# A change to a kernel

A Trainium2 kernel in raw Bass. Each change is traced through the code before it is run; then its result is given, and at the end why.

## The inputs

The reference program's inputs, by name, type and shape:

~~~text
x: float32 [50000, 128]
src: int32 [25000]
dst: int32 [25000]
edge_attr3_4x1: float32 [25000, 4, 1]
edge_attr_70: float32 [25000, 70]
L0_gnn_Wf: float32 [449, 128]
L0_gnn_bf: float32 [128]
L0_gnn_Wq: float32 [128, 128]
L0_gnn_Wk: float32 [128, 128]
L0_gnn_Wa: float32 [128, 1]
L0_gnn_Wu: float32 [128, 128]
L0_gnn_bu: float32 [128]
~~~

## The kernel

This version passes the check below. Parts that the changes do not touch are left out, as marked.

~~~python
from contextlib import ExitStack
import struct
import concourse.bass as bass
from concourse import mybir
F32 = mybir.dt.float32
I32 = mybir.dt.int32
ALU = mybir.AluOpType
ACT = mybir.ActivationFunctionType
N = 50000
E = 25000
D = 128
H = 4
HF = D // H
EF = 65
AF = 70
EPS = 1e-5
Q = 4
ST = Q * 128
NS = -(-E // ST)
LASTP = (E - (NS - 1) * ST) // Q
LP0 = LASTP // 16 * 16
assert LASTP * Q == E - (NS - 1) * ST
W = 264
FZ, FA, FE, FX = 1, 129, 130, 134
FAR = W - 1
NPT = 6
C = 392
M = 128 * C
B = 8
NB = C // B
SN = 512
EP, EC = 125, 200
MID = (N - 1) / 2
BIAS = 255.5
PAD_ID = 2 * E
PAD = struct.unpack("f", struct.pack("I", int(N - MID + BIAS) << 16 | PAD_ID))[0]
FAR_OFF = float(1 << 20)
FLIPS = {k: 2 if k == 9 else 1 for k in range(1, 17)}
EARLY = [(k, j) for k in range(1, 10) for j in range(k - 1, -1, -1)]
PER_STEP = 9
TURN0 = len(EARLY) // PER_STEP
TURNS = 14
SORT_STEPS = TURN0 + TURNS
AHEAD = 3
DECODE = SORT_STEPS - AHEAD
SORT2 = DECODE + 3
SPREAD = SORT2 + SORT_STEPS
LATE = SPREAD + 2
FAR_STEPS = 8
DR = 3
DC = N // 128 // DR
DMAIN = DC * DR * 128
DREST = N - DMAIN
DSLOTS = 44
def sort_before(k):
    return 1 + sum(FLIPS[i] + 2 * i + (2 if i >= 10 else 0) for i in range(1, k))
SORTED = sort_before(17)
def sort_at(k):
    return k * (k - 1) // 2 % 2
def turn_at(q):
    k = 10 + q // 2
    n = sort_before(k) + FLIPS[k]
    if q % 2 == 0:
        return k, sort_at(k), n
    return k, (sort_at(k) + 1 + k - 9) % 2, n + 1 + 2 * (k - 9)
def build(nc, x, src, dst, e_in, ea_in, Wf, bf, Wq, Wk, Wa, Wu, bu, out):
    rows_e = nc.dram_tensor("rows_e", (2 * E + 8, W), F32).ap()
    pairs = rows_e[0:2 * E, :].rearrange("(e r) w -> e (r w)", r=2)
    sorted_d = nc.dram_tensor("sorted_d", (128 * SN,), F32).ap()
    far_d = nc.dram_tensor("far_d", (128 * SN,), F32).ap()
    x1s = nc.dram_tensor("x1s", (M, D), F32).ap()
    da_d = nc.dram_tensor("da_d", (M, D + 1), F32).ap()
    res_d = nc.dram_tensor("res_d", (M, D), F32).ap()
    u = [nc.dram_tensor(f"u{i}", (M, D), F32).ap() for i in range(3)]
    total = [nc.dram_tensor(f"total{i}", (M, D), F32).ap() for i in range(2)]
    with ExitStack() as ctx:
        def sb(name, shape, dt=F32, stage=None):
            return (stage or ctx).enter_context(nc.sbuf_tensor(name, shape, dt))
        def sem(name):
            return ctx.enter_context(nc.semaphore(name))
        psum = ctx.enter_context(nc.psum_tensor("psum", [128, 4096], F32))
        bank = [psum[:, i * 512:(i + 1) * 512] for i in range(8)]
# ... lines 83 to 111 left out
        after = sb("after", [128, 128], F32, held)
# ... lines 113 to 179 left out
        def attr_count(s):
            return (s // 4 + 1) * 16 + (16 if s == NS - 1 else 0)
        def put_count(i):
            return sum(32 if s == NS - 1 else 16 for s in range(i, NS, NPT))
# ... lines 184 to 314 left out
                def turn(n, q):
                    k, a, count = turn_at(q)
                    pe.wait_ge(srt_set[n], count)
                    for i in range(4):
                        c = slice(i * 128, (i + 1) * 128)
                        t = pe.transpose(side[:, c], srt[a][:, c], ident[:, :])
                    t.then_inc(srt_turned[n], 1)
# ... lines 322 to 382 left out
                def copy_sorted(n, q):
                    k, a, count = turn_at(q)
                    act.wait_ge(srt_turned[n], q + 1)
                    act.copy(srt[1 - a][:, :], side[:, :]).then_inc(srt_set[n], 1)
# ... lines 387 to 390 left out
                def attention(s):
                    act.wait_ge(masked_set, s + 1)
                    act.activation(pt[s % NPT][:, :, 0, FA], masked[:, :], ACT.Tanh).then_inc(att_set, 1)
                    act.wait_ge(att_set, s + 1)
                    if s >= 1:
                        act.wait_ge(msg_w_set, s)
                    act.activation(exp_att[:, :], pt[s % NPT][:, :, 0, FA], ACT.Exp).then_inc(exp_set, 1)
# ... lines 398 to 454 left out
                def weights():
                    v.wait_ge(w_in, 96)
                    v.wait_ge(w_t, 1)
                    v.tensor_copy(wqk_t[:, 0, :], side[:, 0:128]).then_inc(w_tc, 1)
                    v.tensor_scalar(wqk_t[:, 1, :], side[:, 128:256], wa[:, 0:1], float(D) ** -0.5,
                                    ALU.mult, ALU.mult).then_inc(w_tc, 1)
                    v.tensor_tensor(w_src[:, 0, :], w_raw[:, 0, :], w_raw[:, 2, :], ALU.add).then_inc(w_set, 1)
                    v.tensor_tensor(w_dst[:, :], w_raw[:, 1, :], w_raw[:, 2, :], ALU.subtract).then_inc(w_set, 1)
                    v.wait_ge(w_m, 1)
                    v.tensor_copy(w_src[:, 1, :], side[:, 256:384]).then_inc(w_set, 1)
# ... lines 465 to 479 left out
                def compare(n, a, s, count):
                    v.wait_ge(srt_set[n], count)
                    lo, hi = (srt[a][:, :].rearrange("p (g t s) -> p g t s", t=2, s=s)[:, :, i, :] for i in range(2))
                    lo_out, hi_out = (srt[1 - a][:, :].rearrange("p (g t s) -> p g t s", t=2, s=s)[:, :, i, :]
                                      for i in range(2))
                    v.tensor_tensor(lo_out, lo, hi, ALU.min).then_inc(srt_set[n], 1)
                    v.tensor_tensor(hi_out, lo, hi, ALU.max).then_inc(srt_set[n], 1)
# ... lines 487 to 504 left out
                def message_weights(s):
                    v.wait_ge(exp_set, s + 1)
                    if s >= 2:
                        v.wait_ge(z_set, s - 1)
                    v.tensor_tensor(w_msg[s % 2][:, :], exp_att[:, :], mask[s % 2][:, :], ALU.mult
                                    ).then_inc(msg_w_set, 1)
# ... lines 511 to 602 left out
                def far_ends():
                    v.wait_ge(srt_set[1], SORTED)
                    v.tensor_scalar(row_bits[:, :], srt[0][:, :].bitcast(I32), 0xFFFF, None, ALU.bitwise_and
                                    ).then_inc(far_set, 1)
                    v.wait_ge(far_set, 1)
                    rows, two = (a[:, :].rearrange("p (c w) -> p c w", w=2) for a in (row_bits, far_pair))
                    for i in range(2):
                        v.tensor_copy(two[:, :, i], rows[:, :, 1 - i]).then_inc(far_set, 1)
# ... lines 611 to 657 left out
        inv = sb("inv", [128, C, H])
        cont_in = sb("cont_in", [128, C])
        inv_first = sb("inv_first", [128, H])
        cross_sum = sb("cross_sum", [128, D])
        far_row = sb("far_row", [128, C], I32)
        out_idx = sb("out_idx", [128, C], I32)
        fix_idx = sb("fix_idx", [128, 1], I32)
        goes_on = [sb(f"goes_on{i}", [128, B * D]) for i in range(2)]
        last_z = sb("last_z", [128, D + 1])
        cross = sb("cross", [128, D])
        rows_g = sb("rows_g", [128, D + 1])
        x_a = sb("x_a", [128, D])
        res1 = sb("res1", [128, D])
# ... lines 671 to 679 left out
        res = [sb(f"new_res{i}", [128, B, D]) for i in range(3)]
# ... lines 681 to 684 left out
        NG = 5
# ... lines 686 to 699 left out
        NP = NB + 1
        def wide(b):
            return B if b < NB - 1 else B // 2
        def first(b):
            return min(b * B, C - B) if b < NB else C - B // 2
        def halves(b):
            return sum(wide(k) // 4 for k in range(b + 1))
        def rows_landed(b):
            return (len(range(b % NG, NS, NPT)) * Q * 2 + times(b, NG) * B - (B - wide(b))) * 16
        def da_stored(b):
            return put_count(b % 3) + times(b, 3) * 16
# ... lines 711 to 715 left out
        f_carried, f_rows, f_dec, f_sum, f_turned, f_turned_sb, f_mm, f_norm, f_new, f_out, f_log = (
            sem("f_" + n) for n in ("carried", "rows", "dec", "sum", "turned", "turned_sb", "mm", "norm", "new", "out",
                                    "log"))
        cont_set, wt_set, last_done, far_row_set, idx_set = (
            sem("n_" + n) for n in ("cont_set", "wt_set", "last_done", "far_row_set", "idx_set"))
        def times(b, n):
            return b // n + 1
        def sorted_rows(t, b, w=D):
            return t[0:M, :].rearrange("(p c) f -> p c f", c=C)[:, first(b):first(b) + wide(b), 0:w]
        def z_view(b):
            return z_psum[b % 2][:, 0:D * wide(b)].rearrange("p (f j) -> p f j", j=wide(b))
        def own_sync(sp):
            for b in range(NP + 2):
                if b < NP:
                    sp.wait_ge(s_da, b + 1)
                    sp.dma_start(sorted_rows(da_d, b, D + 1), da[b % 3][:, 0:wide(b), :]).then_inc(put_out[b % 3], 16)
                if b >= 2:
                    k = b - 2
                    sp.wait_ge(s_normed, k + 1)
                    sp.dma_start(sorted_rows(x1s, k), normed[k % 3][:, 0:wide(k), :]).then_inc(x1_out[k % 3], 16)
# ... lines 736 to 754 left out
            def update(b):
                if b >= 1:
                    pe.wait_ge(s_res, b)
                for i in range(wide(b) // 4):
                    pe.matmul(new_psum[:, i * 512:(i + 1) * 512], first_row[:, :],
                              bu8[:, 0:4, :].rearrange("p j f -> p (j f)"), start=True, stop=False)
                pe.wait_ge(s_turned_sb, halves(b))
                for j in range(wide(b)):
                    t = pe.matmul(new_psum[:, j * D:(j + 1) * D], xa_t[b % 2][:, j * 128:(j + 1) * 128], wu[:, :],
                                  start=False, stop=(j % 4 == 3))
                t.then_inc(s_mm, 1)
# ... lines 766 to 789 left out
            def pattern(b):
                if b == 0:
                    act.wait_ge(cont_set, 2)
                if b >= 2:
                    act.wait_ge(s_run, b - 1)
                act.copy(goes_on[b % 2][:, 0:D * wide(b)].rearrange("p (f j) -> p f j", j=wide(b)),
                         cont_in[:, first(b):first(b) + wide(b)].unsqueeze(1).to_broadcast([128, D, wide(b)])).then_inc(s_on, 1)
            def copy_rows(b):
                act.wait_ge(x_in[b % NG], rows_landed(b))
                if b >= 2:
                    act.wait_ge(s_da, b - 1)
                act.copy(z_view(b), gs[b % NG][:, 0:wide(b), FZ:FZ + D].rearrange("p j f -> p f j")).then_inc(s_copied, 1)
            def root(b):
                act.wait_ge(s_mv, b + 1)
                act.activation(log_v[b % 2][:, 0:wide(b)], mv[b % 3][:, 0:wide(b), 1], ACT.Ln, bias=eps_t[:, 0:1]).then_inc(s_log, 1)
                act.wait_ge(s_log, b + 1)
                act.activation(rstd[b % 3][:, 0:wide(b)], log_v[b % 2][:, 0:wide(b)], ACT.Exp, scale=-0.5).then_inc(s_rstd, 1)
# ... lines 807 to 854 left out
        def own_vector(v):
# ... lines 856 to 859 left out
            def new_rows(b):
                v.wait_ge(s_mm, b + 1)
                if b >= 3:
                    v.wait_ge(s_normed, b - 2)
                v.tensor_tensor(res[b % 3][:, 0:wide(b), :], gs[b % NG][:, 0:wide(b), FX:FX + D],
                                new_psum[:, 0:wide(b) * D].rearrange("p (j f) -> p j f", f=D), ALU.add).then_inc(s_res, 1)
                v.wait_ge(s_res, b + 1)
                for j in range(wide(b)):
                    t = v.bn_stats(stats[:, j, :], res[b % 3][:, j, :])
                t.then_inc(s_stat, 1)
                v.wait_ge(s_stat, b + 1)
                for j in range(wide(b)):
                    t = v.bn_aggr(mv[b % 3][:, j, :], stats[:, j, :])
                t.then_inc(s_mv, 1)
# ... lines 874 to 954 left out
            for h in range(H):
                v.tensor_tensor_reduce(tail_junk[:, h, :], e_sum[:, h, :], is_end[:, :], 1.0, 0.0, ALU.mult, ALU.add,
                                       inv_first[:, h:h + 1]).then_inc(wt_set, 1)
            v.memset(cross_sum[:, :], 0.0)
            v.tensor_tensor(skip[:, :], not_last[:, :], is_end[:, :], ALU.max).then_inc(idx_set, 1)
            v.wait_ge(idx_set, 1)
            v.scalar_tensor_tensor(out_idx[:, :], skip[:, :], FAR_OFF, keyf[:, :], ALU.mult, ALU.add).then_inc(idx_set, 1)
# ... lines 962 to 966 left out
        flat = [t[:, :, :].rearrange("p j f -> p (j f)") for t in gs]
        gx = [flat[i][:, 0:B * D] for i in range(4)]
        tail_of = [flat[i][:, B * W - B * D:B * W].rearrange("p (j f) -> p j f", j=B) for i in range(NG)]
        xp = tail_of[0:3]
        tp = [*tail_of[3:5], flat[4][:, 0:B * D].rearrange("p (j f) -> p j f", j=B)]
        us = [t[:, :, :].rearrange("p j f -> p (j f)")[:, 0:B * D].rearrange("p (j f) -> p j f", j=B) for t in da]
        tn = [sb(f"tn{i}", [128, B, D]) for i in range(3)]
        z_all = z_psum[0]
        shared = bank[7].rearrange("p (j f) -> p j f", f=D)
        carry = bank[6][:, 0:D]
        d_turned_psum = bank[5][:, 128:512]
        d_new_psum = bank[6][:, 128:512]
# ... lines 979 to 987 left out
        def d_landed(k):
            return attr_count(NS - 1 - (NS - 1 - k) % 4) + times(k, 4) * 16
# ... lines 990 to 993 left out
        def d_shape(k):
            return (DREST, 1) if k == DC else (128, DR)
        def d_rows(a, k):
            if k == DC:
                return a[DMAIN:N, :].rearrange("(p r) f -> p r f", r=1)
            return a[0:DMAIN, :].rearrange("(p c r) f -> p c r f", p=128, r=DR)[:, k, :, :]
        def d_load(sp, k):
            if 0 <= k <= DC:
                P, RR = d_shape(k)
                if k >= 4:
                    sp.wait_ge(d_res_set, k - 3)
                sp.dma_start(d_x[k % 4][0:P, 0:RR, :], d_rows(x, k)).then_inc(attr_in[k % 4], 16)
        def d_store(sp, k):
            if 0 <= k <= DC:
                P, RR = d_shape(k)
                sp.wait_ge(d_normed_set, k + 1)
                sp.dma_start(d_rows(out, k), d_normed[k % 4][0:P, 0:RR, :]).then_inc(d_out[k % 4], 16)
        def d_tensor(pe, k):
            if k > DC:
                return
            P, RR = d_shape(k)
# ... lines 1015 to 1031 left out
        def d_scalar(act, k):
            if k <= DC:
                P, RR = d_shape(k)
# ... lines 1035 to 1038 left out
            if 2 <= k <= DC + 2:
                n = k - 2
                P, RR = d_shape(n)
# ... lines 1042 to 1047 left out
            if 3 <= k <= DC + 3:
                n = k - 3
                P, RR = d_shape(n)
# ... lines 1051 to 1057 left out
        def d_vector(v, k):
            if 2 <= k <= DC + 2:
                n = k - 2
                P, RR = d_shape(n)
                v.wait_ge(d_rstd_set, n + 1)
                v.scalar_tensor_tensor(d_shift[n % 3][0:P, 0:RR], d_mv[n % 3][0:P, 0:RR, 0], -1.0,
                                       d_rstd[n % 3][0:P, 0:RR], ALU.mult, ALU.mult).then_inc(d_shift_set, 1)
            if 1 <= k <= DC + 1:
                n = k - 1
                P, RR = d_shape(n)
                v.wait_ge(d_mm, n + 1)
                if n >= 3:
                    v.wait_ge(d_normed_set, n - 2)
                v.tensor_tensor(d_res[n % 3][0:P, 0:RR, :], d_x[n % 4][0:P, 0:RR, :],
                                d_new_psum[0:P, 0:RR * D].rearrange("p (r f) -> p r f", f=D), ALU.add
                                ).then_inc(d_res_set, 1)
                v.wait_ge(d_res_set, n + 1)
                for r in range(RR):
                    t = v.bn_stats(d_stats[0:P, r, :], d_res[n % 3][0:P, r, :])
                t.then_inc(d_stat, 1)
                v.wait_ge(d_stat, n + 1)
                for r in range(RR):
                    t = v.bn_aggr(d_mv[n % 3][0:P, r, :], d_stats[0:P, r, :])
                t.then_inc(d_mv_set, 1)
        xp_in = [sem(f"o_xp_in{i}") for i in range(3)]
        def res_stored(k):
            return times(NP - 1 - (NP - 1 - k) % 3, 3) * 16 + times(k, 3) * 16
        put_rows = [sem(f"o_put_rows{i}") for i in range(3)]
        o_res, o_stat, o_mv, o_log, o_rstd, o_shift, o_normed = (
            sem("o_" + n) for n in ("res", "stat", "mv", "log", "rstd", "shift", "normed"))
        def o_root(act, k):
            act.wait_ge(o_mv, k + 1)
            act.activation(log_v[k % 2][:, :], mv[k % 3][:, :, 1], ACT.Ln, bias=eps_t[:, 0:1]).then_inc(o_log, 1)
            act.wait_ge(o_log, k + 1)
            act.activation(rstd[k % 3][:, :], log_v[k % 2][:, :], ACT.Exp, scale=-0.5).then_inc(o_rstd, 1)
        def o_scale(act, k):
            act.wait_ge(o_shift, k + 1)
            if k >= 3:
                act.wait_ge(put_rows[k % 3], times(k - 3, 3) * B * 16)
            for j in range(B):
                t = act.activation(normed[k % 3][:, j, :], res[k % 3][:, j, :], ACT.Identity,
                                   bias=shift[k % 3][:, j:j + 1], scale=rstd[k % 3][:, j:j + 1])
            t.then_inc(o_normed, 1)
        def o_shifts(v, k):
            v.wait_ge(o_rstd, k + 1)
            v.scalar_tensor_tensor(shift[k % 3][:, :], mv[k % 3][:, :, 0], -1.0, rstd[k % 3][:, :],
                                   ALU.mult, ALU.mult).then_inc(o_shift, 1)
        def o_rows(v, k):
            v.wait_ge(xp_in[k % 3], times(k, 3) * 16)
            v.wait_ge(tn_set, (2 * NB + k + 1) * 2)
            if k >= 3:
                v.wait_ge(o_normed, k - 2)
                v.wait_ge(x1_out[k % 3], res_stored(k - 3))
            v.scalar_tensor_tensor(res[k % 3][:, :, :], xp[k % 3], 2.0, tn[k % 3][:, :, :], ALU.mult, ALU.add
                                   ).then_inc(o_res, 1)
            v.wait_ge(o_res, k + 1)
            for j in range(B):
                t = v.bn_stats(stats[:, j, :], res[k % 3][:, j, :])
            t.then_inc(o_stat, 1)
            v.wait_ge(o_stat, k + 1)
            for j in range(B):
                t = v.bn_aggr(mv[k % 3][:, j, :], stats[:, j, :])
            t.then_inc(o_mv, 1)
        def o_put(g, bound, k):
            g.wait_ge(o_normed, k + 1)
            for j in range(B):
                c = k * B + j
                g.indirect_dma_start(out[:, :], bass.IndirectOffsetOnAxis(ap=out_idx[:, c:c + 1], axis=0),
                                     normed[k % 3][:, j, :], None, bounds_check=bound, oob_is_err=False
                                     ).then_inc(put_rows[k % 3], 16)
        PIECES = [(b, 0, B) for b in range(NB - 1)] + [(NB - 1, 0, B // 2), (NB - 1, B // 2, B)]
        NPC = len(PIECES)
        RUNS = 2 * NPC - 1
        g_in = [sem(f"h_g_in{i}") for i in range(4)]
        t_in = [sem(f"h_t_in{i}") for i in range(3)]
        u_out = [sem(f"h_u_out{i}") for i in range(3)]
        t_out = [sem(f"h_t_out{i}") for i in range(3)]
        (g_part, z_part, us_part, u_part_out) = (
            sem("h_" + n) for n in ("g_part", "z_part", "us_part", "u_part_out"))
        (z_set, run_set, us_set, shared_set, tn_set, last_kept, carried, x_set, x_out, on_set) = (
            sem("h_" + n) for n in ("z_set", "run_set", "us_set", "shared_set", "tn_set",
                                    "last_kept", "carried", "x_set", "x_out", "on_set"))
        def hop(h):
            source = x1s if h == 0 else u[h - 1]
            share = (1.0, 0.5, 1.0 / 6, 1.0 / 24)[h]
            so_far = (None, u[0], total[0], total[1])[h]
            target = (None, total[0], total[1], None)[h]
            def dense_at(b):
                if h < 3 and 1 <= b <= (DC + 4 - 2 * DSLOTS if h == 2 else DSLOTS):
                    return h * DSLOTS + b - 1
                return None
            done = h * NB
            t0 = (h - 1) * NB
            def slot(b, m, n):
                return n * ((NB - 1 - b % m) // m + 1) + b // m
            def rows(t, b):
                return t[0:M, :].rearrange("(p c) f -> p c f", c=C)[:, b * B:(b + 1) * B, :]
            def outs(i, n):
                return slot(i, 3, n + 1) * 16
            def by_head(t):
                return t.rearrange("p j (h f) -> p j h f", h=H)
            def per_head(w):
                return w.unsqueeze(3).to_broadcast([128, w.shape[1], H, HF])
            def half(t, i):
                return t.rearrange("p (j t) f -> p j t f", t=2)[:, :, i, :]
            def landed(b):
                n = (slot(b, 4, h) + 1) * B * 16
                return n - (h + (b == NB - 1)) * B // 2 * 16 if b % 4 == (NB - 1) % 4 else n
            def gxv(i):
                return gx[i].rearrange("p (j f) -> p j f", j=B)
            def hop_sync(sp):
                if h == 1:
                    sp.wait_ge(x_out, 16)
                elif h:
                    for i in range(3):
                        sp.wait_ge(t_out[i], outs(i, h - 2))
                for b in range(NB + 1):
                    if h and b < NB:
                        if h > 1 or b >= 3:
                            sp.wait_ge(tn_set, (t0 + b - 2) * 2)
                        sp.dma_start(tp[b % 3], rows(so_far, b)).then_inc(t_in[b % 3], 16)
                        if h == 3:
                            if b >= 3:
                                sp.wait_ge(o_res, b - 2)
                            sp.dma_start(xp[b % 3], rows(x1s, b)).then_inc(xp_in[b % 3], 16)
                    if dense_at(b) is not None:
                        d_load(sp, dense_at(b) + 1)
                    if h == 3 and b >= 1:
                        sp.wait_ge(o_res, b)
                        sp.dma_start(rows(res_d, b - 1), res[(b - 1) % 3][:, :, :]).then_inc(x1_out[(b - 1) % 3], 16)
                    if dense_at(b) is not None:
                        d_store(sp, dense_at(b) - 4)
                    if h == 2 and b == DC + 5 - 2 * DSLOTS:
                        d_store(sp, DC)
                    if h < 3 and b >= 1:
                        k = b - 1
                        def total_out(n):
                            sp.wait_ge(tn_set, (t0 + n + 1) * 2)
                            sp.dma_start(rows(target, n), tn[n % 3][:, :, :]).then_inc(t_out[n % 3], 16)
                        cs = slice(0, B)
                        if k == NB - 1:
                            cs = slice(B // 2, B)
                            sp.wait_ge(us_part, h + 1)
                            sp.dma_start(rows(u[h], k)[:, 0:B // 2, :], us[k % 3][:, 0:B // 2, :]
                                         ).then_inc(u_part_out, 16)
                        sp.wait_ge(us_set, done + k + 1)
                        sp.dma_start(rows(u[h], k)[:, cs, :], us[k % 3][:, cs, :]).then_inc(u_out[k % 3], 16)
                        if h and k < NB - 2:
                            total_out(k)
                        if h and k == NB - 1:
                            sp.wait_ge(x_out, (h + 1) * 16)
                            total_out(k - 1)
                            total_out(k)
            def hop_gpsimd(g):
                bound = g.to_reg(N - 1) if h == 3 else None
                if h == 0:
                    g.wait_ge(far_row_set, 1)
                if h == 3:
                    for i in range(4):
                        g.wait_ge(d_out[(DC - i) % 4], times(DC - i, 4) * 16)
                    g.wait_ge(idx_set, 4)
                for b in range(NB):
                    if b >= 4:
                        g.wait_ge(z_set, done + b - 3)
                    for j in range(B):
                        c = b * B + j
                        g.indirect_dma_start(gx[b % 4][:, j * D:(j + 1) * D], None, source[:, :],
                                             bass.IndirectOffsetOnAxis(ap=far_row[:, c:c + 1], axis=0)
                                             ).then_inc(g_part if C - B <= c < C - B // 2 else g_in[b % 4], 16)
                    if h == 3 and b >= 4:
                        o_put(g, bound, b - 4)
                if h < 3:
                    for i in range(3):
                        g.wait_ge(u_out[i], outs(i, h))
                    g.wait_ge(u_part_out, h * 16 + 16)
                    g.wait_ge(x_set, 2 * h + 1)
                    g.indirect_dma_start(u[h][0:M, :], bass.IndirectOffsetOnAxis(ap=first_idx[:, 0:1], axis=0),
                                         cross[:, :], None, compute_op=ALU.add).then_inc(x_out, 16)
                    g.wait_ge(x_out, h * 16 + 16)
                else:
                    o_put(g, bound, NB - 4)
                    o_put(g, bound, NB - 3)
                    for i in range(3):
                        g.wait_ge(x1_out[(NB - 1 - i) % 3], res_stored(NB - 1 - i))
                    g.indirect_dma_start(rows_g[:, 0:D], None, res_d[:, :], bass.IndirectOffsetOnAxis(
                        ap=first_idx[:, 0:1], axis=0)).then_inc(f_rows, 16)
                    o_put(g, bound, NB - 2)
                    o_put(g, bound, NB - 1)
                    g.wait_ge(f_new, 2)
                    g.indirect_dma_start(out[:, :], bass.IndirectOffsetOnAxis(ap=fix_idx[:, 0:1], axis=0),
                                         new1[:, :], None, bounds_check=bound, oob_is_err=False).then_inc(f_out, 16)
                    for i in range(3):
                        g.wait_ge(put_rows[(NB - 1 - i) % 3], times(NB - 1 - i, 3) * B * 16)
                    g.wait_ge(f_out, 32)
            def hop_tensor(pe):
                for b in range(NB):
                    if dense_at(b) is not None:
                        d_tensor(pe, dense_at(b))
                pe.wait_ge(last_kept, (h + 1) * NPC)
                pe.matmul(carry, chain[:, :], last_z[:, 0:D], start=True, stop=True).then_inc(carried, 1)
            def summed_up(i, n):
                return n * RUNS + 1 + 2 * i
            def hop_scalar(act):
                def spread(i):
                    b, c0, c1 = PIECES[i]
                    if h == 0 and i == 0:
                        act.wait_ge(cont_set, 3)
                    if i >= 2:
                        act.wait_ge(run_set, summed_up(i - 2, h))
                    elif h:
                        act.wait_ge(run_set, summed_up(NPC - 2 + i, h - 1))
                    n = c1 - c0
                    act.copy(goes_on[i % 2][:, 0:n * D].rearrange("p (f j) -> p f j", j=n),
                             cont_in[:, b * B + c0:b * B + c1].unsqueeze(1).to_broadcast([128, D, n])
                             ).then_inc(on_set, 1)
                spread(0)
                for b in range(NB):
# ... lines 1275 to 1277 left out
                        spread(b + 1)
                    if b == NB - 2:
                        spread(b + 2)
                    if h and b < NB - 1:
                        act.wait_ge(us_set, done + b + 1)
                        for i in range(2):
                            if b or i:
                                act.wait_ge(tn_set, (t0 + b) * 2 + i)
                            act.mul(shared, half(us[b % 3], i), share).then_inc(shared_set, 1)
                    if h == 3:
                        if b >= 1:
                            o_root(act, b - 1)
                        if b >= 2:
                            o_scale(act, b - 2)
                if h == 3:
                    o_root(act, NB - 1)
                    o_scale(act, NB - 2)
                    o_scale(act, NB - 1)
                    act.wait_ge(f_norm, 7)
                    act.activation(log_v1[:, :], mv1[:, 1:2], ACT.Ln, bias=eps_t[:, 0:1]).then_inc(f_log, 1)
                    act.wait_ge(f_log, 3)
                    act.activation(rstd1[:, :], log_v1[:, :], ACT.Exp, scale=-0.5).then_inc(f_log, 1)
                    act.wait_ge(f_norm, 8)
                    act.activation(new1[:, :], res1[:, :], ACT.Identity, bias=shift1[:, 0:1], scale=rstd1[:, 0:1]
                                   ).then_inc(f_new, 1)
            def hop_vector(v):
                def room_for_total(b):
                    v.wait_ge(t_in[b % 3], slot(b, 3, h - 1) * 16 + 16)
                    if h == 2 or h == 1 and b >= 3 or h == 3 and b < 3:
                        v.wait_ge(t_out[b % 3], slot(b, 3, h - 1) * 16)
                def add_total(b, i):
                    if i == 0:
                        room_for_total(b)
                    v.wait_ge(shared_set, ((h - 1) * (NB - 1) + b) * 2 + i + 1)
                    v.tensor_tensor(half(tn[b % 3][:, :, :], i), shared, half(tp[b % 3], i), ALU.add
                                    ).then_inc(tn_set, 1)
                def piece(i):
                    b, c0, c1 = PIECES[i]
                    z = z_all[:, 0:(c1 - c0) * D]
                    return b, c0, c1, z, z.rearrange("p (f j) -> p f j", j=c1 - c0)
                def weigh(i):
                    b, c0, c1, z, zf = piece(i)
                    if h or i:
                        v.wait_ge(last_kept, h * NPC + i)
                        if i == NPC - 1:
                            v.wait_ge(us_part, h + 1)
                        else:
                            v.wait_ge(us_set, done + b)
                    return v.tensor_tensor(zf.rearrange("p (h f) j -> p j h f", h=H),
                                           by_head(gxv(b % 4)[:, c0:c1, 0:D]),
                                           per_head(wt_rest[:, c0:c1, :] if b == NB - 1 else wt[:, b * B + c0:b * B + c1, :]), ALU.mult)
                def go_on(i):
                    b, c0, c1, z, zf = piece(i)
                    if i == 0:
                        return
                    v.wait_ge(last_kept, h * NPC + i)
                    c = b * B + c0
                    v.scalar_tensor_tensor(zf[:, :, 0], last_z[:, 0:D], cont[:, c:c + 1], zf[:, :, 0],
                                           ALU.mult, ALU.add).then_inc(run_set, 1)
                def add_up_runs(i):
                    b, c0, c1, z, zf = piece(i)
                    if i:
                        v.wait_ge(run_set, summed_up(i, h) - 1)
                    v.wait_ge(on_set, h * NPC + i + 1)
                    v.tensor_tensor_scan(z, goes_on[i % 2][:, 0:(c1 - c0) * D], z, 0.0, ALU.mult, ALU.add
                                         ).then_inc(run_set, 1)
                def keep_last(i):
                    b, c0, c1, z, zf = piece(i)
                    v.wait_ge(run_set, summed_up(i, h))
                    v.tensor_copy(last_z[:, 0:D], zf[:, :, c1 - c0 - 1]).then_inc(last_kept, 1)
                def divide(i):
                    b, c0, c1, z, zf = piece(i)
                    return v.tensor_tensor(by_head(us[b % 3][:, c0:c1, :]), zf.rearrange("p (h f) j -> p j h f", h=H),
                                           per_head(inv[:, b * B + c0:b * B + c1, :]), ALU.mult)
                for b in range(NB - 1):
                    v.wait_ge(g_in[b % 4], landed(b))
                    weigh(b).then_inc(z_set, 1)
                    if h and b >= 1:
                        add_total(b - 1, 0)
                    v.wait_ge(z_set, done + b + 1)
                    go_on(b)
                    if h and b >= 1:
                        add_total(b - 1, 1)
                    add_up_runs(b)
                    keep_last(b)
                    if h < 3 and b >= 3:
                        v.wait_ge(u_out[b % 3], slot(b, 3, h) * 16)
                    if h and b >= 3:
                        v.wait_ge(shared_set, ((h - 1) * (NB - 1) + b - 2) * 2)
                    divide(b).then_inc(us_set, 1)
                    if dense_at(b) is not None:
                        d_vector(v, dense_at(b))
                    if h == 3 and b >= 2:
# ... lines 1371 to 1373 left out
                b, m, i = NB - 1, B // 2, NPC - 2
                v.wait_ge(g_part, (h + 1) * m * 16)
                weigh(i).then_inc(z_part, 1)
                if h == 3:
                    add_total(b - 1, 0)
                    add_total(b - 1, 1)
                    room_for_total(b)
                v.wait_ge(z_part, h + 1)
                go_on(i)
                add_up_runs(i)
                keep_last(i)
                if h < 3:
                    v.wait_ge(u_out[b % 3], slot(b, 3, h) * 16)
                if h:
                    v.wait_ge(shared_set, ((h - 1) * (NB - 1) + b - 2) * 2)
                divide(i).then_inc(us_part, 1)
                if h == 3:
                    v.wait_ge(us_part, h + 1)
                    v.scalar_tensor_tensor(tn[b % 3][:, 0:m, :], us[b % 3][:, 0:m, :], share, tp[b % 3][:, 0:m, :],
                                           ALU.mult, ALU.add)
                if h == 3:
                    o_shifts(v, b - 2)
                    o_rows(v, b - 1)
                v.wait_ge(g_in[b % 4], landed(b))
                weigh(i + 1).then_inc(z_set, 1)
                v.wait_ge(z_set, done + b + 1)
                go_on(i + 1)
                add_up_runs(i + 1)
                keep_last(i + 1)
                divide(i + 1).then_inc(us_set, 1)
                if h == 3:
                    v.wait_ge(us_set, done + b + 1)
                    v.scalar_tensor_tensor(tn[b % 3][:, m:B, :], us[b % 3][:, m:B, :], share, tp[b % 3][:, m:B, :],
                                           ALU.mult, ALU.add).then_inc(tn_set, 2)
                if h == 3:
                    o_shifts(v, b - 1)
                    o_rows(v, b)
                v.wait_ge(carried, h + 1)
                v.tensor_tensor(cross[:, :].rearrange("p (h f) -> p h f", h=H),
                                carry.rearrange("p (h f) -> p h f", h=H),
                                inv_first[:, :].unsqueeze(2).to_broadcast([128, H, HF]), ALU.mult
                                ).then_inc(x_set, 1)
                if h:
                    v.wait_ge(x_set, 2 * h)
                    v.scalar_tensor_tensor(cross_sum[:, :], cross[:, :], share, cross_sum[:, :], ALU.mult, ALU.add
                                           ).then_inc(x_set, 1)
                if 1 <= h <= 2:
                    add_total(b - 1, 0)
                    add_total(b - 1, 1)
                    room_for_total(b)
                    v.wait_ge(us_set, done + b + 1)
                    v.scalar_tensor_tensor(tn[b % 3][:, :, :], us[b % 3], share, tp[b % 3], ALU.mult, ALU.add
                                           ).then_inc(tn_set, 2)
                if h == 3:
                    o_shifts(v, b)
                    v.wait_ge(f_rows, 32)
                    v.wait_ge(x_set, 7)
                    v.wait_ge(o_normed, NB)
                    v.tensor_tensor(res1[:, :], rows_g[:, 0:D], cross_sum[:, :], ALU.add).then_inc(f_norm, 1)
                    v.wait_ge(f_norm, 5)
                    v.bn_stats(stats1[:, :], res1[:, :]).then_inc(f_norm, 1)
                    v.wait_ge(f_norm, 6)
                    v.bn_aggr(mv1[:, :], stats1[:, :]).then_inc(f_norm, 1)
                    v.wait_ge(f_log, 4)
                    v.scalar_tensor_tensor(shift1[:, :], mv1[:, 0:1], -1.0, rstd1[:, :], ALU.mult, ALU.mult
                                           ).then_inc(f_norm, 1)
            return hop_sync, hop_gpsimd, hop_tensor, hop_scalar, hop_vector
        hops = [hop(h) for h in range(4)]
        with nc.Block(no_gpsimd_drain=True) as block:
            @block.sync
            def _(sp):
                own_sync(sp)
                d_load(sp, 0)
                for hop_of in hops:
                    hop_of[0](sp)
            @block.gpsimd
            def _(g):
                own_gpsimd(g)
                for hop_of in hops:
                    hop_of[1](g)
            @block.scalar
            def _(act):
                own_scalar(act)
                for hop_of in hops:
                    hop_of[3](act)
            @block.vector
            def _(v):
                own_vector(v)
                for hop_of in hops:
                    hop_of[4](v)
            @block.tensor
            def _(pe):
                own_tensor(pe)
                for hop_of in hops:
                    hop_of[2](pe)
_INS = ['x', 'src', 'dst', 'edge_attr3_4x1', 'edge_attr_70', 'L0_gnn_Wf', 'L0_gnn_bf', 'L0_gnn_Wq', 'L0_gnn_Wk',
        'L0_gnn_Wa', 'L0_gnn_Wu', 'L0_gnn_bu']
def kernel(**inputs):
# ... lines 1472 to 1477 left out
    for name in _INS:
        a = _np.ascontiguousarray(inputs[name])
        arrays[f"in_{name}_dram"] = a
        args.append(nc.dram_tensor(f"in_{name}_dram", a.shape, _mybir.dt.from_np(a.dtype), kind="ExternalInput").ap())
    args.append(nc.dram_tensor("out_0_dram", (N, D), _mybir.dt.float32, kind="ExternalOutput").ap())
# ... lines 1483 to 1486 left out
~~~

## The check

Each version is built for the chip and then run in the instruction-level simulator with its race detector on. The run must end, and the outputs must be finite and agree with the reference within bounds. A version can fail by a data race, a semaphore race, a deadlock, NaN or inf, wrong values, a read of memory that it has not written, or a refusal by the build. The simulator fills memory that was never written with NaN and refuses most reads of bytes that still belong to an earlier tile.

## Change 1, to the kernel above

~~~diff
--- before.py
+++ after.py
@@ -72,7 +72,6 @@
     da_d = nc.dram_tensor("da_d", (M, D + 1), F32).ap()
     res_d = nc.dram_tensor("res_d", (M, D), F32).ap()
     u = [nc.dram_tensor(f"u{i}", (M, D), F32).ap() for i in range(3)]
-    total = [nc.dram_tensor(f"total{i}", (M, D), F32).ap() for i in range(2)]
     with ExitStack() as ctx:
         def sb(name, shape, dt=F32, stage=None):
             return (stage or ctx).enter_context(nc.sbuf_tensor(name, shape, dt))
@@ -658,7 +657,6 @@
         inv = sb("inv", [128, C, H])
         cont_in = sb("cont_in", [128, C])
         inv_first = sb("inv_first", [128, H])
-        cross_sum = sb("cross_sum", [128, D])
         far_row = sb("far_row", [128, C], I32)
         out_idx = sb("out_idx", [128, C], I32)
         fix_idx = sb("fix_idx", [128, 1], I32)
@@ -955,7 +953,6 @@
             for h in range(H):
                 v.tensor_tensor_reduce(tail_junk[:, h, :], e_sum[:, h, :], is_end[:, :], 1.0, 0.0, ALU.mult, ALU.add,
                                        inv_first[:, h:h + 1]).then_inc(wt_set, 1)
-            v.memset(cross_sum[:, :], 0.0)
             v.tensor_tensor(skip[:, :], not_last[:, :], is_end[:, :], ALU.max).then_inc(idx_set, 1)
             v.wait_ge(idx_set, 1)
             v.scalar_tensor_tensor(out_idx[:, :], skip[:, :], FAR_OFF, keyf[:, :], ALU.mult, ALU.add).then_inc(idx_set, 1)
@@ -968,11 +965,8 @@
         gx = [flat[i][:, 0:B * D] for i in range(4)]
         tail_of = [flat[i][:, B * W - B * D:B * W].rearrange("p (j f) -> p j f", j=B) for i in range(NG)]
         xp = tail_of[0:3]
-        tp = [*tail_of[3:5], flat[4][:, 0:B * D].rearrange("p (j f) -> p j f", j=B)]
         us = [t[:, :, :].rearrange("p j f -> p (j f)")[:, 0:B * D].rearrange("p (j f) -> p j f", j=B) for t in da]
-        tn = [sb(f"tn{i}", [128, B, D]) for i in range(3)]
         z_all = z_psum[0]
-        shared = bank[7].rearrange("p (j f) -> p j f", f=D)
         carry = bank[6][:, 0:D]
         d_turned_psum = bank[5][:, 128:512]
         d_new_psum = bank[6][:, 128:512]
@@ -1103,12 +1097,12 @@
             v.scalar_tensor_tensor(shift[k % 3][:, :], mv[k % 3][:, :, 0], -1.0, rstd[k % 3][:, :],
                                    ALU.mult, ALU.mult).then_inc(o_shift, 1)
         def o_rows(v, k):
-            v.wait_ge(xp_in[k % 3], times(k, 3) * 16)
-            v.wait_ge(tn_set, (2 * NB + k + 1) * 2)
+            v.wait_ge(xp_in[k % 3], (3 * len(range(k % 3, NB, 3)) + times(k, 3)) * 16)
+            v.wait_ge(us_set, 3 * NB + k + 1)
             if k >= 3:
                 v.wait_ge(o_normed, k - 2)
                 v.wait_ge(x1_out[k % 3], res_stored(k - 3))
-            v.scalar_tensor_tensor(res[k % 3][:, :, :], xp[k % 3], 2.0, tn[k % 3][:, :, :], ALU.mult, ALU.add
+            v.scalar_tensor_tensor(res[k % 3][:, :, :], xp[k % 3], 2.0, us[k % 3], ALU.mult, ALU.add
                                    ).then_inc(o_res, 1)
             v.wait_ge(o_res, k + 1)
             for j in range(B):
@@ -1129,25 +1123,20 @@
         NPC = len(PIECES)
         RUNS = 2 * NPC - 1
         g_in = [sem(f"h_g_in{i}") for i in range(4)]
-        t_in = [sem(f"h_t_in{i}") for i in range(3)]
         u_out = [sem(f"h_u_out{i}") for i in range(3)]
-        t_out = [sem(f"h_t_out{i}") for i in range(3)]
         (g_part, z_part, us_part, u_part_out) = (
             sem("h_" + n) for n in ("g_part", "z_part", "us_part", "u_part_out"))
-        (z_set, run_set, us_set, shared_set, tn_set, last_kept, carried, x_set, x_out, on_set) = (
-            sem("h_" + n) for n in ("z_set", "run_set", "us_set", "shared_set", "tn_set",
+        (z_set, run_set, us_set, div_set, last_kept, carried, x_set, x_out, on_set) = (
+            sem("h_" + n) for n in ("z_set", "run_set", "us_set", "div_set",
                                     "last_kept", "carried", "x_set", "x_out", "on_set"))
         def hop(h):
             source = x1s if h == 0 else u[h - 1]
-            share = (1.0, 0.5, 1.0 / 6, 1.0 / 24)[h]
-            so_far = (None, u[0], total[0], total[1])[h]
-            target = (None, total[0], total[1], None)[h]
+            factor = (0.25, 1.0 / 3, 0.5, 1.0)[h]
             def dense_at(b):
                 if h < 3 and 1 <= b <= (DC + 4 - 2 * DSLOTS if h == 2 else DSLOTS):
                     return h * DSLOTS + b - 1
                 return None
             done = h * NB
-            t0 = (h - 1) * NB
             def slot(b, m, n):
                 return n * ((NB - 1 - b % m) // m + 1) + b // m
             def rows(t, b):
@@ -1158,28 +1147,21 @@
                 return t.rearrange("p j (h f) -> p j h f", h=H)
             def per_head(w):
                 return w.unsqueeze(3).to_broadcast([128, w.shape[1], H, HF])
-            def half(t, i):
-                return t.rearrange("p (j t) f -> p j t f", t=2)[:, :, i, :]
             def landed(b):
                 n = (slot(b, 4, h) + 1) * B * 16
                 return n - (h + (b == NB - 1)) * B // 2 * 16 if b % 4 == (NB - 1) % 4 else n
             def gxv(i):
                 return gx[i].rearrange("p (j f) -> p j f", j=B)
             def hop_sync(sp):
-                if h == 1:
-                    sp.wait_ge(x_out, 16)
-                elif h:
-                    for i in range(3):
-                        sp.wait_ge(t_out[i], outs(i, h - 2))
+                if h == 0:
+                    sp.wait_ge(f_out, 16)
                 for b in range(NB + 1):
-                    if h and b < NB:
-                        if h > 1 or b >= 3:
-                            sp.wait_ge(tn_set, (t0 + b - 2) * 2)
-                        sp.dma_start(tp[b % 3], rows(so_far, b)).then_inc(t_in[b % 3], 16)
-                        if h == 3:
-                            if b >= 3:
-                                sp.wait_ge(o_res, b - 2)
-                            sp.dma_start(xp[b % 3], rows(x1s, b)).then_inc(xp_in[b % 3], 16)
+                    if b < NB:
+                        if h or b >= 3:
+                            sp.wait_ge(us_set, done + b - 2)
+                        if h == 3 and b >= 3:
+                            sp.wait_ge(o_res, b - 2)
+                        sp.dma_start(xp[b % 3], rows(x1s, b)).then_inc(xp_in[b % 3], 16)
                     if dense_at(b) is not None:
                         d_load(sp, dense_at(b) + 1)
                     if h == 3 and b >= 1:
@@ -1191,9 +1173,6 @@
                         d_store(sp, DC)
                     if h < 3 and b >= 1:
                         k = b - 1
-                        def total_out(n):
-                            sp.wait_ge(tn_set, (t0 + n + 1) * 2)
-                            sp.dma_start(rows(target, n), tn[n % 3][:, :, :]).then_inc(t_out[n % 3], 16)
                         cs = slice(0, B)
                         if k == NB - 1:
                             cs = slice(B // 2, B)
@@ -1202,12 +1181,6 @@
                                          ).then_inc(u_part_out, 16)
                         sp.wait_ge(us_set, done + k + 1)
                         sp.dma_start(rows(u[h], k)[:, cs, :], us[k % 3][:, cs, :]).then_inc(u_out[k % 3], 16)
-                        if h and k < NB - 2:
-                            total_out(k)
-                        if h and k == NB - 1:
-                            sp.wait_ge(x_out, (h + 1) * 16)
-                            total_out(k - 1)
-                            total_out(k)
             def hop_gpsimd(g):
                 bound = g.to_reg(N - 1) if h == 3 else None
                 if h == 0:
@@ -1230,7 +1203,7 @@
                     for i in range(3):
                         g.wait_ge(u_out[i], outs(i, h))
                     g.wait_ge(u_part_out, h * 16 + 16)
-                    g.wait_ge(x_set, 2 * h + 1)
+                    g.wait_ge(x_set, h + 1)
                     g.indirect_dma_start(u[h][0:M, :], bass.IndirectOffsetOnAxis(ap=first_idx[:, 0:1], axis=0),
                                          cross[:, :], None, compute_op=ALU.add).then_inc(x_out, 16)
                     g.wait_ge(x_out, h * 16 + 16)
@@ -1278,12 +1251,6 @@
                         spread(b + 1)
                     if b == NB - 2:
                         spread(b + 2)
-                    if h and b < NB - 1:
-                        act.wait_ge(us_set, done + b + 1)
-                        for i in range(2):
-                            if b or i:
-                                act.wait_ge(tn_set, (t0 + b) * 2 + i)
-                            act.mul(shared, half(us[b % 3], i), share).then_inc(shared_set, 1)
                     if h == 3:
                         if b >= 1:
                             o_root(act, b - 1)
@@ -1301,16 +1268,6 @@
                     act.activation(new1[:, :], res1[:, :], ACT.Identity, bias=shift1[:, 0:1], scale=rstd1[:, 0:1]
                                    ).then_inc(f_new, 1)
             def hop_vector(v):
-                def room_for_total(b):
-                    v.wait_ge(t_in[b % 3], slot(b, 3, h - 1) * 16 + 16)
-                    if h == 2 or h == 1 and b >= 3 or h == 3 and b < 3:
-                        v.wait_ge(t_out[b % 3], slot(b, 3, h - 1) * 16)
-                def add_total(b, i):
-                    if i == 0:
-                        room_for_total(b)
-                    v.wait_ge(shared_set, ((h - 1) * (NB - 1) + b) * 2 + i + 1)
-                    v.tensor_tensor(half(tn[b % 3][:, :, :], i), shared, half(tp[b % 3], i), ALU.add
-                                    ).then_inc(tn_set, 1)
                 def piece(i):
                     b, c0, c1 = PIECES[i]
                     z = z_all[:, 0:(c1 - c0) * D]
@@ -1347,24 +1304,31 @@
                     v.tensor_copy(last_z[:, 0:D], zf[:, :, c1 - c0 - 1]).then_inc(last_kept, 1)
                 def divide(i):
                     b, c0, c1, z, zf = piece(i)
-                    return v.tensor_tensor(by_head(us[b % 3][:, c0:c1, :]), zf.rearrange("p (h f) j -> p j h f", h=H),
+                    to = by_head(us[b % 3][:, c0:c1, :]) if h == 3 else zf.rearrange("p (h f) j -> p j h f", h=H)
+                    return v.tensor_tensor(to, zf.rearrange("p (h f) j -> p j h f", h=H),
                                            per_head(inv[:, b * B + c0:b * B + c1, :]), ALU.mult)
+                def new_rows(i):
+                    b, c0, c1, z, zf = piece(i)
+                    if h == 3:
+                        return divide(i)
+                    v.wait_ge(last_kept, h * NPC + i + 1)
+                    divide(i).then_inc(div_set, 1)
+                    v.wait_ge(xp_in[b % 3], slot(b, 3, h) * 16 + 16)
+                    v.wait_ge(div_set, h * NPC + i + 1)
+                    return v.scalar_tensor_tensor(us[b % 3][:, c0:c1, :], zf.rearrange("p f j -> p j f"), factor,
+                                                  xp[b % 3][:, c0:c1, :], ALU.mult, ALU.add)
                 for b in range(NB - 1):
                     v.wait_ge(g_in[b % 4], landed(b))
                     weigh(b).then_inc(z_set, 1)
-                    if h and b >= 1:
-                        add_total(b - 1, 0)
                     v.wait_ge(z_set, done + b + 1)
                     go_on(b)
-                    if h and b >= 1:
-                        add_total(b - 1, 1)
                     add_up_runs(b)
                     keep_last(b)
                     if h < 3 and b >= 3:
                         v.wait_ge(u_out[b % 3], slot(b, 3, h) * 16)
-                    if h and b >= 3:
-                        v.wait_ge(shared_set, ((h - 1) * (NB - 1) + b - 2) * 2)
-                    divide(b).then_inc(us_set, 1)
+                    if h == 3 and b >= 3:
+                        v.wait_ge(o_res, b - 2)
+                    new_rows(b).then_inc(us_set, 1)
                     if dense_at(b) is not None:
                         d_vector(v, dense_at(b))
                     if h == 3 and b >= 2:
@@ -1374,62 +1338,36 @@
                 b, m, i = NB - 1, B // 2, NPC - 2
                 v.wait_ge(g_part, (h + 1) * m * 16)
                 weigh(i).then_inc(z_part, 1)
-                if h == 3:
-                    add_total(b - 1, 0)
-                    add_total(b - 1, 1)
-                    room_for_total(b)
                 v.wait_ge(z_part, h + 1)
                 go_on(i)
                 add_up_runs(i)
                 keep_last(i)
                 if h < 3:
                     v.wait_ge(u_out[b % 3], slot(b, 3, h) * 16)
-                if h:
-                    v.wait_ge(shared_set, ((h - 1) * (NB - 1) + b - 2) * 2)
-                divide(i).then_inc(us_part, 1)
-                if h == 3:
-                    v.wait_ge(us_part, h + 1)
-                    v.scalar_tensor_tensor(tn[b % 3][:, 0:m, :], us[b % 3][:, 0:m, :], share, tp[b % 3][:, 0:m, :],
-                                           ALU.mult, ALU.add)
+                new_rows(i).then_inc(us_part, 1)
                 if h == 3:
                     o_shifts(v, b - 2)
-                    o_rows(v, b - 1)
                 v.wait_ge(g_in[b % 4], landed(b))
                 weigh(i + 1).then_inc(z_set, 1)
                 v.wait_ge(z_set, done + b + 1)
                 go_on(i + 1)
                 add_up_runs(i + 1)
                 keep_last(i + 1)
-                divide(i + 1).then_inc(us_set, 1)
-                if h == 3:
-                    v.wait_ge(us_set, done + b + 1)
-                    v.scalar_tensor_tensor(tn[b % 3][:, m:B, :], us[b % 3][:, m:B, :], share, tp[b % 3][:, m:B, :],
-                                           ALU.mult, ALU.add).then_inc(tn_set, 2)
+                new_rows(i + 1).then_inc(us_set, 1)
                 if h == 3:
                     o_shifts(v, b - 1)
                     o_rows(v, b)
                 v.wait_ge(carried, h + 1)
-                v.tensor_tensor(cross[:, :].rearrange("p (h f) -> p h f", h=H),
-                                carry.rearrange("p (h f) -> p h f", h=H),
-                                inv_first[:, :].unsqueeze(2).to_broadcast([128, H, HF]), ALU.mult
-                                ).then_inc(x_set, 1)
-                if h:
-                    v.wait_ge(x_set, 2 * h)
-                    v.scalar_tensor_tensor(cross_sum[:, :], cross[:, :], share, cross_sum[:, :], ALU.mult, ALU.add
-                                           ).then_inc(x_set, 1)
-                if 1 <= h <= 2:
-                    add_total(b - 1, 0)
-                    add_total(b - 1, 1)
-                    room_for_total(b)
-                    v.wait_ge(us_set, done + b + 1)
-                    v.scalar_tensor_tensor(tn[b % 3][:, :, :], us[b % 3], share, tp[b % 3], ALU.mult, ALU.add
-                                           ).then_inc(tn_set, 2)
+                v.scalar_tensor_tensor(cross[:, :].rearrange("p (h f) -> p h f", h=H),
+                                       carry.rearrange("p (h f) -> p h f", h=H), factor,
+                                       inv_first[:, :].unsqueeze(2).to_broadcast([128, H, HF]), ALU.mult, ALU.mult
+                                       ).then_inc(x_set, 1)
                 if h == 3:
                     o_shifts(v, b)
                     v.wait_ge(f_rows, 32)
-                    v.wait_ge(x_set, 7)
+                    v.wait_ge(x_set, 4)
                     v.wait_ge(o_normed, NB)
-                    v.tensor_tensor(res1[:, :], rows_g[:, 0:D], cross_sum[:, :], ALU.add).then_inc(f_norm, 1)
+                    v.tensor_tensor(res1[:, :], rows_g[:, 0:D], cross[:, :], ALU.add).then_inc(f_norm, 1)
                     v.wait_ge(f_norm, 5)
                     v.bn_stats(stats1[:, :], res1[:, :]).then_inc(f_norm, 1)
                     v.wait_ge(f_norm, 6)
~~~

### Trace

1. The hunks, in the diff's order.
 - DRAM `total` goes.
 - SBUF `cross_sum` and its memset go.
 - `tp`, `tn` and `shared` (bank 7) go.
 - `o_rows` waits on a new `xp_in` count and on `us_set` in place of `tn_set`, and reads `us[k % 3]`.
 - Semaphores `t_in`, `t_out`, `shared_set` and `tn_set` go; `div_set` comes.
 - `share` becomes `factor`; `half` and `t0` go.
 - `hop_sync` waits `f_out` 16 in hop 0 and loads `xp[b % 3]` from `x1s` in every hop; the total stores go.
 - The gpsimd wait becomes `x_set, h + 1`.
 - `hop_scalar` loses the `act.mul` into `shared`.
 - `hop_vector` loses `room_for_total` and `add_total`; it gains `new_rows`, in which `divide` writes PSUM in place for h < 3.
 - The block loop gains a wait on `o_res` for h = 3.
 - In the tail, the totals and `o_rows(v, b - 1)` go, and `cross` is scaled by `factor`.

2. Does the arithmetic hold? The old sum was x + u0 + u1/2 + u2/6 + u3/24, plus one more x for the residual. The new hops give x + Px/4, then x + P(.)/3, then x + P(.)/2, then P(.) with factor 1. Adding `xp * 2.0` yields the same polynomial. The `cross` term carries the same factor and is added to `u[h]` at `first_idx`; in hop 3 `res1` adds `cross`. The values agree.

3. Are the `xp` counts right? NB = 49, so residue 0 has 17 blocks and residues 1 and 2 have 16 each. `slot(b, 3, h) * 16 + 16` in hop 1, block 0 is 17*16 + 16 = 288, the eighteenth load of `xp[0]`. In hop 3, `o_rows(0)` waits (51 + 1)*16 = 832, the fifty-second. The counts match.

4. Can an `xp` reload overrun a reader? In hop 0, b = 3 waits `us_set` 1, which is block 0 done. In hop 1, b = 0 waits only 49 - 2 = 47, while block 48 of hop 0 also used `xp[0]`. The sync queue has, however, already executed `sp.wait_ge(us_set, done + k + 1)` with k = 48, so 49 was seen in hop 0's last trip. In hop 3, b = 3 waits `o_res` 1, after `o_rows(0)` has read `xp[0]`. No overrun follows.

5. Does the first `xp` load meet the own phase, which reads `gs` columns FX..? `tail_of` covers floats 1088..2111 of each `gs` tile, and `gx` covers 0..1023, so the gathers are disjoint from it. The guard is `sp.wait_ge(f_out, 16)`. The final `g.wait_ge(f_out, 32)` with a single increment in hop 3 shows that the own phase contributes 16. The issue point in `own_gpsimd` is left out, so its predecessors cannot be read here.

6. Is the in-place division legal and ordered? `divide` reads `zf` in PSUM and `inv` in SBUF, which is one PSUM tensor input; the Trainium skill's PSUM page allows at most one for VectorE. Input and output use the same view, so each element is read and written at its own address. `keep_last` has read `zf` before that, since `v.wait_ge(last_kept, h * NPC + i + 1)` stands in front. The sum waits `div_set` before reading. The VectorE page warns that a same-engine read after write needs such a wait, and it is present. The next `weigh` waits `us_set` (or `us_part` for the last piece), so `z` is free.

7. Do the `x_set` totals agree? One increment per hop: gpsimd waits 1, 2, 3 and the vector queue waits 4 in hop 3. They agree.

8. Which blocks get `o_rows` in hop 3? The callers in print are in the tail. Before the change, with b = 48, the tail ran `o_shifts(46)`, `o_rows(47)`, later `o_shifts(47)`, `o_rows(48)`, and last `o_shifts(48)`. Afterwards it runs `o_shifts(46)`, `o_shifts(47)`, `o_rows(48)`, `o_shifts(48)`. The remaining calls are in lines 1371-1373, which are left out.

9. Could the unseen three lines supply `o_rows(47)`? They are untouched: one hunk ends at old line 1370 (1347 + 24 - 1), the next starts at 1374, and the new numbering 1335 to 1337 has the same three lines. In the passing code the loop (b up to 47) could not have run `o_rows(47)`. Its old wait was `tn_set` ≥ (98 + 48)*2 = 292, and the increments for block 47 come from `add_total(47, ...)`, which stood in the tail of the same vector queue. A call in the loop would have stopped the engine. So the loop covers blocks 0 to 46, and the removed tail line was the only call for block 47.

10. What happens at run time in hop 3's tail? After `o_rows(46)`, `o_mv` stands at 47. `o_shifts(46)` waits `o_rstd` 47, which the scalar engine's `o_root(46)` supplies. The last pieces are then computed. Next, `o_shifts(v, b - 1)` with b = 48 waits `v.wait_ge(o_rstd, k + 1)`, that is 48. The forty-eighth `o_rstd` increment comes from `o_root(act, 47)`, which first does `act.wait_ge(o_mv, 48)`. `o_mv` is incremented by `o_rows` alone, and the next one, `o_rows(48)`, is behind the stuck `o_shifts(47)` on the vector queue.

11. Can another engine break this? Sync, at b = 48, loads `xp[0]` and then waits `o_res` 48 to store block 47; `o_res` is at 47. Gpsimd reaches `o_put(47)` only with `o_normed` 48, and earlier sits in the `x1_out` waits for `res_d`. Vector, scalar, sync and gpsimd all wait on the missing block.

12. Is anything met earlier? The new `o_res` wait in the loop asks 45 at b = 47, already reached by `o_rows(44)`. The `us` slots in hops 0 to 2 are guarded by `u_out`. Nothing printed fails before hop 3. The one partly unseen place is the guard in step 5, which is only a possibility. The missing `o_rows(47)` is certain on every schedule. The forecast is that the run stops in hop 3's tail with vector waiting for `o_rstd` 48 and scalar waiting for `o_mv` 48.

Verdict before the run: it deadlocks (chance of passing: 4 in 100).

### Result

The version deadlocked.

~~~text
DeadlockException: Deadlock detected!
simulate(): machine quiescent with 8 timeline(s) still parked — deadlock:
  Core 0: ACT waits for DVE, DVE waits for ACT.
  Core 0: ACT is stuck at I-18957 (Activation, kernel.py:1084): o_mv (Sem222) is 47 and must be >= 48. DVE I-27154 (BNStatsAggregate, kernel.py:1113) would add 1, but comes 19 instructions after I-27131, where DVE is stuck.
  Core 0: DVE is stuck at I-27131 (TensorScalarPtr, kernel.py:1097): o_rstd (Sem224) is 47 and must be >= 48. ACT I-18959 (Activation, kernel.py:1086) would add 1, but comes 1 instruction after I-18957, where ACT is stuck; 1 more instruction would add to it.
  Core 0: PE is stuck at I-30109 (EventSemaphore): barrier_Pool_Activation_PE_DVE_SP_release (Sem97) is 0 and must be >= 1. PL I-30115 (EventSemaphore) would add 4, but comes 32 instructions after I-14827, where PL is stuck.
  Core 0: PL is stuck at I-14827 (DMACopy, kernel.py:1119): o_normed (Sem226) is 46 and must be >= 47. ACT I-18969 (Activation, kernel.py:1092) would add 1, but comes 10 instructions after I-18957, where ACT is stuck; 2 more instructions would add to it.
  Core 0: SP is stuck at I-8253 (DMACopy, kernel.py:1169): o_res (Sem220) is 47 and must be >= 48. DVE I-27136 (TensorScalarPtr, kernel.py:1105) would add 1, but comes 3 instructions after I-27131, where DVE is stuck.
~~~

## Trying a fix

Steps 8 to 10 found it: `o_mv` 47 against 48 and `o_rstd` 47 against 48 are the missing `o_rows(47)`. Step 11 is one block off: PL needs `o_normed` 47, for `o_put(46)`. The repair must restore that call before `o_shifts(47)`.

~~~diff
--- before.py
+++ after.py
@@ -1348,4 +1348,5 @@
                 if h == 3:
                     o_shifts(v, b - 2)
+                    o_rows(v, b - 1)
                 v.wait_ge(g_in[b % 4], landed(b))
                 weigh(i + 1).then_inc(z_set, 1)
~~~

`o_rows(47)` waits for `us_set` 195, which the loop's last block has given, and reads `us[2]` and `xp[2]`, which block 48 does not touch. It raises `o_res` and `o_mv` to 48, which frees sync and scalar. The sums at the end of hop 3 and the results have not been checked yet; the left-out wait behind `f_out` 16 is the remaining doubt. Passing is likely. Chance of passing: 84 in 100.

The patched version passed the check.

The run confirms the missing call as the cause and settles the forecast's doubt about the sums and `f_out` for the simulator only; the patched version was not run on a chip. The patch cures the fault: block 47's rows and statistics are computed again, in the vector queue's old order. It gives back one deleted line and no more of the change, whose hunks no run tested alone.

## Why change 1 failed

The rule comes from the code: a wait whose count needs an increment that lies behind it in program order, directly or through another engine, never ends. Before the change, the deleted call stood ahead of `o_shifts(v, b - 1)` in the tail and raised `o_mv` in time. A chip would hang too (not run); the Trainium skill's page on debugging hangs names an unsatisfiable set of semaphore waits as a usual cause.

The trace in hindsight. The forecast was right and by the true cause. Steps 8 to 10 decided it: the deleted call, the hunk arithmetic with the old `tn_set` wait, and the cycle between the two engines.

Step 11 is false in "earlier sits in the `x1_out` waits": gpsimd stops before them, in `o_put(g, bound, NB - 3)`, because the scalar engine's `o_scale(46)` comes after the stuck `o_root(47)`. Step 10 is false in "The last pieces are then computed": only one piece, `i + 1` = 49, follows `o_shifts(46)`.

Step 9 inferred what the unseen loop lines cover; the message's count of `o_mv` agrees with it. Step 5's guard rested on left-out lines; the patched version settles it for the simulator only.

To carry over. When a rewrite of pipelined code deletes a stage call beside obsolete ones, count each remaining stage's calls per block, and check that no wait needs an increment that comes only behind it, directly or through another engine.
